# adaLN transformer block in raw Bass: semaphore waits around the modulation projections that share one PSUM bank with the attention output

A Trainium2 kernel in raw Bass, reviewed for correctness before it was run.

## The reference

~~~python
import numpy as np
import jax
import jax.numpy as jnp
def _softmax(x, axis=-1):
    return jax.nn.softmax(x, axis=axis)
def _gelu(x):
    return jax.nn.gelu(x, approximate=True)
def _silu(x):
    return jax.nn.silu(x)
def _sigmoid(x):
    return jax.nn.sigmoid(x)
def _layernorm(x, axis=-1, eps=1e-05):
    m = jnp.mean(x, axis=axis, keepdims=True)
    v = jnp.var(x, axis=axis, keepdims=True)
    return (x - m) / jnp.sqrt(v + eps)
def _scatter_add(tgt, idx, src, axis=0):
    return tgt.at[idx].add(src)
def _segment_sum(src, seg, n):
    return jax.ops.segment_sum(src, seg, n)
kernel_name = 'mk_adaln_d1_jaxref_r4_bde05e'
def setup_inputs(seed: int=0):
    np.random.seed(seed)
    _w = jnp.asarray
    def _L0_attn_setup():
        import jax, jax.numpy as jnp
        import numpy as np
        ROPE_THETA = 10000.0
        def _apply_rope(x, theta=ROPE_THETA):
            L, d_k = (x.shape[-2], x.shape[-1])
            inv_freq = 1.0 / theta ** (jnp.arange(0, d_k, 2, dtype=jnp.float32) / d_k)
            ang = jnp.arange(L, dtype=jnp.float32)[:, None] * inv_freq[None, :]
            ang = jnp.repeat(ang, 2, axis=-1)
            xr = x.reshape(x.shape[:-1] + (d_k // 2, 2))
            rot = jnp.stack((-xr[..., 1], xr[..., 0]), axis=-1).reshape(x.shape)
            return x * jnp.cos(ang) + rot * jnp.sin(ang)
        key = jax.random.key(seed)
        k1, k2, k3 = jax.random.split(key, 3)
        B, L, D = (2, 512, 512)
        std_qkv = np.sqrt(2.0 / (D + 3 * D)).astype(np.float32)
        std_o = np.sqrt(2.0 / (D + D)).astype(np.float32)
        return {'x': jax.random.normal(k1, (B, L, D), dtype=jnp.float32), 'W_qkv': jax.random.normal(k2, (3 * D, D), dtype=jnp.float32) * std_qkv, 'W_o': jax.random.normal(k3, (D, D), dtype=jnp.float32) * std_o}
    _L0_attn_in = _L0_attn_setup()
    def _L0_ffn_setup():
        import jax, jax.numpy as jnp
        import numpy as np
        TOP_K = 2
        key = jax.random.key(seed)
        k0, k1, k2, k3 = jax.random.split(key, 4)
        B, S, D, E, H = (4, 256, 512, 16, 256)
        x = jax.random.normal(k0, (B, S, D), jnp.float32) * 0.02
        Wg = jax.random.normal(k1, (E, D), jnp.float32) * 0.02
        balance_bias = jnp.zeros((E,), jnp.float32)
        W1 = jax.random.normal(k2, (E, D, H), jnp.float32) * 0.02
        W2 = jax.random.normal(k3, (E, H, D), jnp.float32) * 0.02
        return {'x': x, 'Wg': Wg, 'balance_bias': balance_bias, 'W1': W1, 'W2': W2}
    _L0_ffn_in = _L0_ffn_setup()
    _L0_c = _w((lambda *s: np.random.randn(*s).astype(np.float32) * 0.05)(4, 512))
    _L0_wmod = _w((lambda *s: np.random.randn(*s).astype(np.float32) * 0.05)(512, 6 * 512) * 512 ** (-0.5))
    _d = {'L0_attn_x': _L0_attn_in['x'], 'L0_attn_W_qkv': _L0_attn_in['W_qkv'], 'L0_attn_W_o': _L0_attn_in['W_o'], 'L0_ffn_Wg': _L0_ffn_in['Wg'], 'L0_ffn_balance_bias': _L0_ffn_in['balance_bias'], 'L0_ffn_W1': _L0_ffn_in['W1'], 'L0_ffn_W2': _L0_ffn_in['W2'], 'L0_c': _L0_c, 'L0_wmod': _L0_wmod}
    _x0 = _d['L0_attn_x']
    _d['L0_attn_x'] = jax.random.normal(jax.random.fold_in(jax.random.key(seed), 1), (4, 1024, 512), dtype=_x0.dtype)
    del _x0
    return _d
def reference(L0_attn_x, L0_attn_W_qkv, L0_attn_W_o, L0_ffn_Wg, L0_ffn_balance_bias, L0_ffn_W1, L0_ffn_W2, L0_c, L0_wmod):
    def _L0_attn_ref(x, W_qkv, W_o):
        import jax, jax.numpy as jnp
        import numpy as np
        ROPE_THETA = 10000.0
        def _apply_rope(x, theta=ROPE_THETA):
            L, d_k = (x.shape[-2], x.shape[-1])
            inv_freq = 1.0 / theta ** (jnp.arange(0, d_k, 2, dtype=jnp.float32) / d_k)
            ang = jnp.arange(L, dtype=jnp.float32)[:, None] * inv_freq[None, :]
            ang = jnp.repeat(ang, 2, axis=-1)
            xr = x.reshape(x.shape[:-1] + (d_k // 2, 2))
            rot = jnp.stack((-xr[..., 1], xr[..., 0]), axis=-1).reshape(x.shape)
            return x * jnp.cos(ang) + rot * jnp.sin(ang)
        B, L, D = x.shape
        H = 16
        dh = D // H
        qkv = jnp.einsum('bld,ed->ble', x, W_qkv)
        q, k, v = jnp.split(qkv, 3, axis=-1)
        q = q.reshape(B, L, H, dh).transpose(0, 2, 1, 3)
        k = k.reshape(B, L, H, dh).transpose(0, 2, 1, 3)
        v = v.reshape(B, L, H, dh).transpose(0, 2, 1, 3)
        q = _apply_rope(q)
        k = _apply_rope(k)
        scale = 1.0 / np.sqrt(dh).astype(np.float32)
        att = jnp.einsum('bhqd,bhkd->bhqk', q, k) * scale
        causal = jnp.tril(jnp.ones((L, L), dtype=bool))
        att = jnp.where(causal, att, -jnp.inf)
        p = jax.nn.softmax(att, axis=-1)
        y = jnp.einsum('bhqk,bhkd->bhqd', p, v)
        y = y.transpose(0, 2, 1, 3).reshape(B, L, D)
        return jnp.einsum('bld,ed->ble', y, W_o)
    def _L0_ffn_ref(x, Wg, balance_bias, W1, W2):
        import jax, jax.numpy as jnp
        import numpy as np
        TOP_K = 2
        B, S, D = x.shape
        E = Wg.shape[0]
        xf = x.reshape(-1, D)
        T = xf.shape[0]
        gate_logits = xf @ Wg.T
        gate_scores = jax.nn.sigmoid(gate_logits + balance_bias)
        topk_scores, topk_idx = jax.lax.top_k(gate_scores, TOP_K)
        topk_scores = topk_scores / (topk_scores.sum(-1, keepdims=True) + 1e-06)
        combine = jnp.zeros((T, E), xf.dtype).at[jnp.arange(T)[:, None], topk_idx].add(topk_scores)
        h = jax.nn.silu(jnp.einsum('td,edh->teh', xf, W1))
        out = jnp.einsum('teh,te,ehd->td', h, combine, W2)
        return out.reshape(B, S, D)
    x = L0_attn_x
    mod = (_silu(L0_c) @ L0_wmod).reshape(L0_c.shape[0], 6, 1, -1)
    sa, ca, ga, sb, cb, gb = (mod[:, 0], mod[:, 1], mod[:, 2], mod[:, 3], mod[:, 4], mod[:, 5])
    ga = (2 * (ga >= 0) - 1) * jnp.maximum(jnp.abs(ga), 0.25)
    gb = (2 * (gb >= 0) - 1) * jnp.maximum(jnp.abs(gb), 0.25)
    h = _layernorm(x, axis=-1) * (1 + ca) + sa
    x = x + ga * _L0_attn_ref(h, L0_attn_W_qkv, L0_attn_W_o)
    h = _layernorm(x, axis=-1) * (1 + cb) + sb
    x = x + gb * _L0_ffn_ref(h, L0_ffn_Wg, L0_ffn_balance_bias, L0_ffn_W1, L0_ffn_W2)
    return x
_drawn_inputs = setup_inputs
def setup_inputs(seed=0):
    import zlib
    import numpy as np
    out = dict(_drawn_inputs(seed))
    spreads = {'L0_ffn_balance_bias': (0.0, 0.8)}
    factors = {'L0_attn_W_qkv': 3.076,
     'L0_attn_W_o': 2.773,
     'L0_ffn_Wg': 4.448,
     'L0_ffn_W1': 4.239,
     'L0_ffn_W2': 4.152}
    for name, (base, spread) in spreads.items():
        noise = np.random.default_rng([zlib.crc32(name.encode()), seed]).standard_normal(out[name].shape)
        drawn = base * np.exp(spread * noise) if base else spread * noise
        out[name] = jnp.asarray(drawn.astype(out[name].dtype))
    for name, factor in factors.items():
        out[name] = (out[name] * factor).astype(out[name].dtype)
    return out
~~~

## The kernel before

This version failed with a data race:

~~~text
PsumBankConflict: PSUM bank conflict (core 0): DVE READ(y_ps) and the earlier PE WRITE(y_ps) both use PSUM bank 7, partitions 0-31, and nothing orders them: the earlier instruction is PE instruction #25 and engine DVE is only synchronized with PE instructions through #16. Two engines may not access one 2048-byte PSUM bank within the same 32-partition quadrant at the same time, reads included and whether or not their bytes overlap (here partitions 0-127 on PE and 0-127 on DVE): the bank is one single-ported RAM per partition and the hardware does not arbitrate. On trn2 the NEFF runs to completion and NRT reports TRAINIUM_NC_ERROR_TYPE_PSUM_COLLISION (NRT_EXEC_COMPLETED_WITH_ERR, code 1004), a colliding read can return corrupted data and a colliding Activation or DVE write is mostly dropped; measured for every pairing of a PE write, an Activation read or write and a DVE read or write in one block, clean across quadrants and across banks. Order the two with a semaphore wait, or put them on different banks. (neuron-cc's scheduler fences such pairs, in a pass concourse does not run; Tile serializes the accesses to each PSUM bank.)
Prior Instruction I-1159 :  PE Matmult out=[dt.float32@y_ps_set+24:[[512, 128], [1, 4]]] in=[dt.float32@c_den_set:[[16, 128], [1, 4]], dt.float32@prob_sum_set+256:[[2048, 128], [1, 128]]] start_tensor_calc=True stop_tensor_calc=False tile_size=(128, 128) tile_position=(0, 0) 
[cut]
~~~

Parts that the change does not touch are left out, as marked.

~~~python
import concourse.bass as bass
from concourse import mybir
from contextlib import ExitStack
B, L, D, H = 4, 1024, 512, 16
DH = D // H
E, F = 16, 256
P = 128
NT = L // P
TT = B * NT
C = D // P
HG = 4
G = H // HG
QC = 512
NQC = L // QC
EPS = 1e-5
SCALE = 1.0 / float(DH) ** 0.5
MROW = 3 * DH
STEPS = 24
GROUPS = B * G
BANKS = 7
PROBS = 4
PRIMED = 1
# ... lines 23 to 29 left out
PAIRS = [(qc, kt, hp) for qc in range(NQC) for kt in range(4 * (qc + 1)) for hp in range(2)]
CHUNK_END = {n: qc for n, (qc, kt, hp) in enumerate(PAIRS) if kt == 4 * qc + 3 and hp}
MAXES = [(h, qt, kc) for qt in range(NT) for h in range(HG) for kc in range(qt // 4 + 1)]
NM = len(MAXES)
HALF_MAXES = [sum(qt < 4 for h, qt, kc in MAXES), NM]
assert len(PAIRS) == STEPS and NM == 2 * STEPS
PROJECT = {project_step(i, t): (i, t) for i in range(GROUPS) for t in range(NT)}
TURN = {step + 2: it for step, it in PROJECT.items()}
NORM_A = {norm_step(b, t): (b, t) for b in range(B) for t in range(NT)}
NORM_B = {step + 1: bt for step, bt in NORM_A.items()}
NORM_C = {step + 2: bt for step, bt in NORM_A.items()}
MAX_FROM = {i: STEPS * (i - 1) + 1 for i in range(GROUPS)}
SCORE = {MAX_FROM[i] + m // 2: (i, m - m % 2) for i in range(GROUPS) for m in range(NM)}
MAX_COMBINE = {MAX_FROM[i] + HALF_MAXES[half] // 2: (i, half) for i in range(GROUPS) for half in range(2)}
MAX_TURN = {step + 1: ih for step, ih in MAX_COMBINE.items()}
TAKE = {STEPS * i + n + 1: (i, qc) for i in range(GROUPS) for n, qc in CHUNK_END.items()}
DEN = {step + 1: iq for step, iq in TAKE.items()}
SECOND = {second_step(b, t): (b, t) for b in range(B) for t in range(NT)}
SECOND_STAT = {step + 1: bt for step, bt in SECOND.items()}
SECOND_H = {step + 2: bt for step, bt in SECOND.items()}
SECOND_T = {step + 3: bt for step, bt in SECOND.items()}
SECOND_L = {step + 4: bt for step, bt in SECOND.items()}
STACK_OUT = {step: (i, t // 2) for step, (i, t) in TURN.items() if t % 2}
STACK_IN = {step + 1: ij for step, ij in STACK_OUT.items()}
LOAD_X = {step - 2: bt for step, bt in NORM_A.items()}
LOAD_W = {project_step(i, 0) - 10: i for i in range(2, GROUPS)}
LOAD_MOD2 = {STEPS * (G * b + G - 1): b for b in range(B)}
GATE_OUT = {step + 8 + n: (b, n) for step, b in LOAD_MOD2.items() for n in range(2)}
LOAD_RES = {step - 2: bt for step, bt in SECOND.items()}
FIRST_STEP, LAST_STEP = min(LOAD_X), max(SECOND_L)
MOD_COL = norm_step(0, 0) + 1
SPLIT = {MOD_COL: 0, -33: 1, -29: 2, -24: 3}
SPLIT_OUT = {-32: 0, -27: 1, -23: 2, -17: 3}
MOD_LOAD = {-36: 2, -35: 3, -26: 4, -20: 5}
MOD_ROW = {-30: 2, -25: 3, -19: 4, -13: 5}
MOD_OUT = {step + 2: k for step, k in MOD_ROW.items()}
FIXED = {-35 + 3 * n: (0, n) for n in range(1 + HG)} | {-9 + 3 * n: (1, n) for n in range(1 + HG)}
TIMELINE = range(FIRST_STEP, LAST_STEP + 1)
SUMS = [0 if kt == 0 else 2 if kt == 1 and qc == 0 else 1 for qc, kt, hp in PAIRS]
# ... lines 69 to 87 left out
RING = [use for step in TIMELINE for use in uses_of(step)]
# ... lines 89 to 100 left out
BANK, BEFORE = place_uses()
SLOTS = -(-(2 * B * L + E * (P - 1)) // P)
assert SLOTS % 4 == 0
SA, CA, GA, SB, CB, GB = range(6)
MB_S, MB_C = 0, 1
def adaln_block(nc, x, w_qkv_t, w_o_t, wg_t, bal, w1, w2, c_t, w_mod, ident, masks, rope, k_ones,
# ... lines 107 to 109 left out
    ALU, ACT, AX = mybir.AluOpType, mybir.ActivationFunctionType, mybir.AxisListType
    ds = bass.ds
    mod_dram = nc.dram_tensor("mod_dram", [6, B, D], f32, kind="Internal").ap()
    w_dram = nc.dram_tensor("w_dram", [2, G, P, C, 384], f32, kind="Internal").ap()
    x1_dram = nc.dram_tensor("x1_dram", [TT, P, D], f32, kind="Internal").ap()
    h2_dram = nc.dram_tensor("h2_dram", [TT * P, D], f32, kind="Internal").ap()
    x_tiles = x.rearrange("b (t p) d -> (b t) p d", p=P)
    ctx = ExitStack()
    with ctx:
        def sem(name):
            return ctx.enter_context(nc.semaphore(name))
# ... lines 121 to 124 left out
        def keep(name, shape, dt=f32):
            return ctx.enter_context(nc.sbuf_tensor(name, shape, dt))
        ident_f = keep("ident_f", [P, P])
        logits = keep("logits", [P, TT, E])
        with ExitStack() as part:
            def sb(name, shape, dt=f32):
                return part.enter_context(nc.sbuf_tensor(name, shape, dt))
# ... lines 132 to 169 left out
            ring = part.enter_context(nc.psum_tensor("ring", [P, BANKS, 512], f32))
            y_ps = part.enter_context(nc.psum_tensor("y_ps", [P, QC], f32))
# ... lines 172 to 190 left out
            masks_ready, fixed_rows = sem("masks_ready"), sem("fixed_rows")
            silu_step, mod_ps, mod_step, mod_ready, mod_out = (
                sem("silu_step"), sem("mod_ps"), sem("mod_step"), sem("mod_ready"), sem("mod_out"))
            mod2_in = sem("mod2_in")
            w_parts_in = [sem("w_parts_in0"), sem("w_parts_in1")]
# ... lines 196 to 217 left out
            PIECES = 6
            stack_dram = nc.dram_tensor("stack_dram", [GROUPS * G, P, 4, 2 * P], f32, kind="Internal").ap()
            with nc.Block() as block:
                @block.sync
                def _(sp):
# ... lines 223 to 272 left out
                    def load_mod(k):
                        if k >= 2:
                            sp.wait_ge(mod_ps, k - 1)
                        sp.dma_start(raw_mod[k % 2], w_mod[:, :, k, :]).then_inc(raw_mod_in[k % 2], 16)
                    def mod_row_out(k):
# ... lines 278 to 281 left out
                    sp.dma_start(ident_f[:, :], ident).then_inc(ident_in, 16)
                    load_mod(CA)
                    for step in TIMELINE:
                        if step == FIRST_STEP + 1:
# ... lines 286 to 315 left out
                def _(pe):
# ... lines 317 to 473 left out
                    def modulation_columns(k):
# ... lines 475 to 477 left out
                        for d in range(C):
                            for c in range(C):
                                at = (C * k + d) * B
                                mm = nc.tensor.matmul(y_ps[:, at:at + B], raw_mod[k][:, c, d * P:d * P + P], c_den[:, c, :],
                                                      start=(c == 0), stop=(c == C - 1))
                        mm.then_inc(mod_ps, 1)
                    def modulation_row(k):
                        pe.wait_ge(raw_mod_in[k % 2], 16 * (k // 2 + 1))
                        pe.wait_ge(mod_ready, k)
                        for c in range(C):
                            mm = nc.tensor.matmul(y_ps[0:B, :], c_den[:, c, :], raw_mod[k % 2][:, c, :],
                                                  start=(c == 0), stop=(c == C - 1))
                        mm.then_inc(mod_ps, 1)
                    pe.wait_ge(ident_in, 16)
                    for step in TIMELINE:
                        if step == MOD_COL:
                            modulation_columns(SA)
                            modulation_columns(CA)
                        if step in MOD_ROW:
                            modulation_row(MOD_ROW[step])
# ... lines 498 to 522 left out
                def _(act):
                    def exponentials(step):
# ... lines 525 to 527 left out
                        if step == 0:
                            act.wait_ge(mod_ps, 6)
                            act.wait_ge(w_split, G)
                        if step >= PROBS:
# ... lines 532 to 543 left out
                    def first_norm(b, t):
# ... lines 545 to 549 left out
                        for c in range(C):
                            nc.scalar.activation(turned[:, c, :], turned[:, c, :], ACT.Identity,
                                                 bias=mod_col[:, SA, c, b:b + 1], scale=mod_col[:, CA, c, b:b + 1])\
                                .then_inc(h_scaled, 1)
                        if b:
# ... lines 555 to 605 left out
                        nc.scalar.copy(h2_t[:, :, :].rearrange("p c n -> p (c n)"), ring[:, BANK[use], :])\
                            .then_inc(h2t_ready, 1)
                    def take_logits(b, t):
                        use = ("logits", b * NT + t)
                        act.wait_ge(logit_ps, b * NT + t + 1)
                        nc.scalar.copy(logits[:, b * NT + t, :], ring[:, BANK[use], 0:E]).then_inc(logit_ready, 1)
                    def load_raw_w(g):
                        act.dma_start(raw_w[g], w_qkv_t[:, :, 384 * g:384 * g + 384]).then_inc(raw_w_in[g], 16)
                    def high_weights(g):
                        act.wait_ge(raw_w_in[g], 16)
                        nc.scalar.copy(w_hi[g], raw_w[g]).then_inc(w_split_hi, 1)
                    load_raw_w(0)
                    nc.scalar.preload_act_table_set("natural_log_exp_and_others")
                    act.wait_ge(c_in, 16)
                    nc.scalar.activation(c_exp[:, :, :], c_sb[:, :, :], ACT.Exp, scale=-1.0).then_inc(silu_step, 1)
                    for step in TIMELINE:
                        if 0 <= step < STEPS * GROUPS:
                            exponentials(step)
                        if step in NORM_B:
                            normalise(*NORM_B[step])
                        if step in SPLIT:
                            high_weights(SPLIT[step])
                        if step == MOD_COL:
                            for g in range(1, G):
                                load_raw_w(g)
                        if step in NORM_C:
                            first_norm(*NORM_C[step])
                        if step in TURN:
                            high_parts(*TURN[step])
                        if step in MAX_TURN:
                            rows_of_max(*MAX_TURN[step])
                        if step in SECOND_T:
                            second_turned(*SECOND_T[step])
                        if step in SECOND_L:
                            take_logits(*SECOND_L[step])
                        if step in TAKE:
                            take_output(*TAKE[step])
                        if step in DEN:
                            logarithm(*DEN[step])
                            reciprocal(*DEN[step])
                        if step in PROJECT:
                            values_of(*PROJECT[step])
                @block.vector
                def _(dve):
                    def maximum(i, m):
                        h, qt, kc = MAXES[m]
                        use = ("max", NM * i + m)
                        width = min((qt + 1) * P - kc * 512, 512)
                        which, t = (0, qt) if qt < 4 else (1 + kc, qt - 4)
                        dve.wait_ge(s_ps, NM * i + m + 1)
                        if m == 0 and i:
                            dve.wait_ge(parts_of_max, 4 * i - 2)
                        if m == HALF_MAXES[0] and i:
                            dve.wait_ge(neg_all_ready, i)
                        nc.vector.tensor_reduce(neg_max[:, which, t, h:h + 1], ring[:, BANK[use], 0:width], AX.X, ALU.max,
                                                negate=True).then_inc(s_max, 1)
                    def parts_of_shift(i, half):
                        u = 2 * i + half
                        neg = neg_all[:, :, :] if half else neg_max[:, 0, :, :]
                        dve.wait_ge(s_max, NM * i + HALF_MAXES[half])
                        if half:
                            if i:
                                dve.wait_ge(parts_of_max, 4 * i)
                            nc.vector.tensor_tensor(neg, neg_max[:, 1, :, :], neg_max[:, 2, :, :], ALU.min)\
                                .then_inc(neg_all_ready, 1)
                            dve.wait_ge(neg_all_ready, i + 1)
                        if u:
                            dve.wait_ge(max_ps, u)
                        nc.vector.tensor_copy(max_tok[:, :, MROW:MROW + 2 * HG:2].bitcast(f32r), neg)\
                            .then_inc(parts_of_max, 1)
                        dve.wait_ge(parts_of_max, 2 * u + 1)
                        nc.vector.tensor_tensor(max_tok[:, :, MROW + 1:MROW + 2 * HG:2], neg,
                                                max_tok[:, :, MROW:MROW + 2 * HG:2], ALU.subtract).then_inc(parts_of_max, 1)
                    def scale_output(i, qc):
                        use = ("den", 2 * i + qc)
                        cols = slice(qc * QC, qc * QC + QC)
                        dve.wait_ge(y_ready, 2 * i + qc + 1)
                        dve.wait_ge(den_exp, 2 * i + qc + 1)
                        nc.vector.tensor_tensor(y_t[:, i % G, cols], y_t[:, i % G, cols], ring[:, BANK[use], :], ALU.mult)\
                            .then_inc(y_scaled, 1)
                    def statistics(b, t):
                        u = b * NT + t
                        if u >= 2:
                            dve.wait_ge(rstd_ready, u - 1)
                        dve.wait_ge(x_in_s[u % 2], 16 * (u // 2 + 1))
                        nc.vector.bn_stats(stats[:, u % 2, :], x_in[:, u % 2, :]).then_inc(stat_step, 1)
                        wait_apart(dve, stat_step, u + 1)
                        nc.vector.bn_aggr(mean_var[:, u % 2, :], stats[:, u % 2, :]).then_inc(stat_ready, 1)
                    def low_norm(b, t):
                        u = b * NT + t
                        use = ("norm", u)
                        cols = slice(t * P, t * P + P)
                        dve.wait_ge(ht_hi, u + 1)
                        nc.vector.tensor_tensor(h_lo[:, :, cols], ring[:, BANK[use], :].rearrange("p (c n) -> p c n", c=C),
                                                h_hi[:, :, cols].bitcast(f32), ALU.subtract).then_inc(ht_lo, 1)
                    def low_parts(i, t):
                        use = ("turn", NT * i + t)
                        cols = slice(t % 2 * P, t % 2 * P + P)
                        dve.wait_ge(parts_hi, NT * i + t + 1)
                        nc.vector.tensor_tensor(parts[:, 1:4:2, cols],
                                                ring[:, BANK[use], 0:2 * P].rearrange("p (s n) -> p s n", s=2),
                                                parts[:, 0:4:2, cols].bitcast(f32), ALU.subtract)\
                            .then_inc(parts_lo, 1)
                    def rope(i, t):
                        u = NT * i + t
                        use = ("project", u)
                        dve.wait_ge(v_ready, u + 1)
                        if u >= 2:
                            dve.wait_ge(turn_ps, u - 1)
                        if u:
                            dve.wait_ge(roped, u)
                        qk = ring[:, BANK[use], 0:256].rearrange("p (s h d) -> p s h d", s=2, d=DH)
                        nc.vector.tensor_tensor(rope_a[:, t % 2, :].rearrange("p (s h d) -> p s h d", s=2, d=DH), qk,
                                                trig[:, 0, :, t, :].unsqueeze(2).to_broadcast([P, 2, HG, DH]),
                                                ALU.mult).then_inc(rope_terms, 1)
                        for half in range(2):
                            lo, src = 16 * half, 16 * (1 - half)
                            nc.vector.tensor_tensor(
                                rope_b[:, :].rearrange("p (s h d) -> p s h d", s=2, d=DH)[:, :, :, lo:lo + 16],
                                qk[:, :, :, src:src + 16],
                                trig[:, 1, :, t, lo:lo + 16].unsqueeze(2).to_broadcast([P, 2, HG, 16]),
                                ALU.mult).then_inc(rope_terms, 1)
                    def sum_probs(step):
                        i, n = divmod(step, STEPS)
                        qc, kt, hp = PAIRS[n]
                        q0 = max(0, kt * P - qc * QC)
                        now, total = probs[:, step % PROBS, :, :], prob_sum[:, hp, :, :]
                        if kt == 1:
                            then = probs[:, (step - 2) % PROBS, :, :]
                            dve.wait_ge(exp_ready, step - 1)
                            if i or qc:
                                dve.wait_ge(den_ps, 2 * i + qc)
                            if q0:
                                nc.vector.tensor_copy(total[:, :, 0:q0], then[:, :, 0:q0]).then_inc(summed[1], 1)
                        else:
                            then = total
                            dve.wait_ge(summed[1], sums_upto(step - 2))
                        dve.wait_ge(exp_ready, step + 1)
                        nc.vector.tensor_tensor(total[:, :, q0:QC], then[:, :, q0:QC], now[:, :, q0:QC], ALU.add)\
                            .then_inc(summed[1], 1)
                    def add_residual(b, t):
                        u = b * NT + t
                        use = ("out", u)
                        dve.wait_ge(o_ps, u + 1)
                        dve.wait_ge(res_in[u % 2], 16 * (u // 2 + 1))
                        nc.vector.tensor_tensor(x1[:, u % 2, :], ring[:, BANK[use], :], x1[:, u % 2, :], ALU.add)\
                            .then_inc(x1_ready, 1)
                    def second_statistics(b, t):
                        u = b * NT + t
                        dve.wait_ge(x1_ready, u + 1)
                        if u >= 2:
                            dve.wait_ge(rstd2_ready, u - 1)
                        nc.vector.bn_stats(stats2[:, u % 2, :], x1[:, u % 2, :]).then_inc(stat2_step, 1)
                        wait_apart(dve, stat2_step, u + 1)
                        nc.vector.bn_aggr(mean_var2[:, u % 2, :], stats2[:, u % 2, :]).then_inc(stat2_ready, 1)
                    def second_normalise(b, t):
                        u = b * NT + t
                        if t == 0:
                            dve.wait_ge(mod2_in, 32 * (b + 1))
                        if u:
                            dve.wait_ge(h2_out, 16 * u)
                            dve.wait_ge(h2t_ps, u)
                        dve.wait_ge(stat2_ready, u + 1)
                        nc.vector.scalar_tensor_tensor(out=h2[:, :], in0=x1[:, u % 2, :],
                                                       scalar=mean_var2[:, u % 2, 0:1], in1=mod_b[:, MB_C, :],
                                                       op0=ALU.subtract, op1=ALU.mult).then_inc(x_hat2, 1)
                        dve.wait_ge(rstd2_ready, u + 1)
                        dve.wait_ge(x_hat2, u + 1)
                        nc.vector.scalar_tensor_tensor(out=h2[:, :], in0=h2[:, :],
                                                       scalar=rstd2[:, u % 2, 1:2], in1=mod_b[:, MB_S, :],
                                                       op0=ALU.mult, op1=ALU.add).then_inc(h2_ready, 1)
                    def low_weights(g):
                        dve.wait_ge(w_split_hi, g + 1)
                        nc.vector.tensor_tensor(w_lo[g], raw_w[g], w_hi[g].bitcast(f32), ALU.subtract).then_inc(w_split, 1)
                    def modulation_columns(k):
                        dve.wait_ge(mod_ps, k + 1)
                        ps = y_ps[:, C * B * k:C * B * k + C * B].rearrange("p (c b) -> p c b", b=B)
                        if k == CA:
                            nc.vector.tensor_scalar_add(mod_col[:, k, :, :], ps, 1.0).then_inc(mod_ready, 1)
                        else:
                            nc.vector.tensor_copy(mod_col[:, k, :, :], ps).then_inc(mod_ready, 1)
                    def modulation_row(k):
                        dve.wait_ge(mod_ps, k + 1)
                        row, ps = mod_row[k], y_ps[0:B, :]
                        if k == CB:
                            nc.vector.tensor_scalar_add(row, ps, 1.0).then_inc(mod_ready, 1)
                        elif k == SB:
                            nc.vector.tensor_copy(row, ps).then_inc(mod_ready, 1)
                        else:
                            step = 0 if k == GA else 3
                            if k == GB:
                                dve.wait_ge(mod_ready, k)
                            sign, size = mod_sign, mod_size
                            nc.vector.tensor_scalar(sign, ps, 0.0, 2.0, ALU.is_ge, ALU.mult).then_inc(mod_step, 1)
                            nc.vector.tensor_scalar(size, ps, -1.0, None, ALU.mult).then_inc(mod_step, 1)
                            dve.wait_ge(mod_step, step + 2)
                            nc.vector.scalar_tensor_tensor(out=size, in0=size, scalar=0.25, in1=ps,
                                                           op0=ALU.max, op1=ALU.max).then_inc(mod_step, 1)
                            dve.wait_ge(mod_step, step + 3)
                            nc.vector.scalar_tensor_tensor(out=row, in0=sign, scalar=-1.0, in1=size,
                                                           op0=ALU.add, op1=ALU.mult).then_inc(mod_ready, 1)
                    nc.vector.memset(max_tok[:, :, :], 0.0)
                    dve.wait_ge(silu_step, 1)
                    nc.vector.tensor_scalar_add(c_den[:, :, :], c_exp[:, :, :], 1.0).then_inc(silu_step, 1)
                    dve.wait_ge(silu_step, 2)
                    nc.vector.reciprocal(c_exp[:, :, :], c_den[:, :, :]).then_inc(silu_step, 1)
                    dve.wait_ge(silu_step, 3)
                    nc.vector.tensor_tensor(c_den[:, :, :], c_exp[:, :, :], c_sb[:, :, :], ALU.mult)\
                        .then_inc(silu_step, 1)
                    for step in TIMELINE:
                        if step == MOD_COL:
                            modulation_columns(SA)
                            modulation_columns(CA)
                        if step in SPLIT:
                            low_weights(SPLIT[step])
                        if step == MOD_COL + 2:
                            dve.wait_ge(const_in, 64)
                            nc.vector.tensor_copy(masks_b[:, :, :], masks_f).then_inc(masks_ready, 1)
                            nc.vector.tensor_copy(ident_b[:, :], ident_f[:, :]).then_inc(masks_ready, 1)
                        if step in MOD_ROW:
                            modulation_row(MOD_ROW[step])
                        if 0 <= step - 1 < STEPS * GROUPS and SUMS[(step - 1) % STEPS] and step % 2 == 0:
                            sum_probs(step - 1)
                        if step in SCORE:
                            maximum(SCORE[step][0], SCORE[step][1])
                        if step in MAX_COMBINE:
                            parts_of_shift(*MAX_COMBINE[step])
                        if step in NORM_A:
                            statistics(*NORM_A[step])
                        if step in SECOND_STAT:
                            second_statistics(*SECOND_STAT[step])
                        if step in SECOND_H:
                            second_normalise(*SECOND_H[step])
                        if step in NORM_C:
                            low_norm(*NORM_C[step])
                        if step in TURN:
                            low_parts(*TURN[step])
                        if step in SECOND:
                            add_residual(*SECOND[step])
                        if step in SCORE:
                            maximum(SCORE[step][0], SCORE[step][1] + 1)
                        if step in DEN:
                            scale_output(*DEN[step])
                        if step in PROJECT:
                            rope(*PROJECT[step])
                @block.gpsimd
                def _(pool):
                    def first_deviation(b, t):
                        u = b * NT + t
                        wait_apart(pool, stat_ready, u + 1)
                        if u >= 2:
                            pool.wait_ge(x_hat_ready, u - 1)
                        nc.gpsimd.tensor_scalar(rstd[:, u % 2, 0:1], mean_var[:, u % 2, 1:2], EPS, None, ALU.add)\
                            .then_inc(rstd_step, 1)
                        pool.wait_ge(rstd_step, u + 1)
                        nc.gpsimd.tensor_tensor(rstd[:, u % 2, 1:2], rstd[:, u % 2, 0:1], neg_half[:, :], ALU.pow)\
                            .then_inc(rstd_pow, 1)
                        pool.wait_ge(rstd_pow, u + 1)
                        nc.gpsimd.tensor_scalar(rstd[:, u % 2, 2:3], mean_var[:, u % 2, 0:1], rstd[:, u % 2, 1:2], -1.0,
                                                ALU.mult, ALU.mult).then_inc(rstd_ready, 1)
                    def second_deviation(b, t):
                        u = b * NT + t
                        wait_apart(pool, stat2_ready, u + 1)
                        nc.gpsimd.tensor_scalar(rstd2[:, u % 2, 0:1], mean_var2[:, u % 2, 1:2], EPS, None, ALU.add)\
                            .then_inc(rstd2_step, 1)
                        pool.wait_ge(rstd2_step, u + 1)
                        nc.gpsimd.tensor_tensor(rstd2[:, u % 2, 1:2], rstd2[:, u % 2, 0:1], neg_half[:, :], ALU.pow)\
                            .then_inc(rstd2_ready, 1)
                    def sum_probs(step):
                        i, n = divmod(step, STEPS)
                        qc, kt, hp = PAIRS[n]
                        q0 = max(0, kt * P - qc * QC)
                        now, total = probs[:, step % PROBS, :, :], prob_sum[:, hp, :, :]
                        if kt == 1:
                            then = probs[:, (step - 2) % PROBS, :, :]
                            pool.wait_ge(exp_ready, step - 1)
                            if i or qc:
                                pool.wait_ge(den_ps, 2 * i + qc)
                            if q0:
                                nc.gpsimd.tensor_copy(total[:, :, 0:q0], then[:, :, 0:q0]).then_inc(summed[0], 1)
                        else:
                            then = total
                            pool.wait_ge(summed[0], sums_upto(step - 2))
                        pool.wait_ge(exp_ready, step + 1)
                        nc.gpsimd.tensor_tensor(total[:, :, q0:QC], then[:, :, q0:QC], now[:, :, q0:QC], ALU.add)\
                            .then_inc(summed[0], 1)
                    def gate_out_weights(b, n):
                        if n == 0:
                            pool.wait_ge(gate_in, 16 * (b + 1))
                            pool.wait_ge(w_out_in, 16 * (b + 1))
                        part = w_out[:, 2 * n:2 * n + 2, :]
                        nc.gpsimd.tensor_tensor(part, part, x1[:, 1:2, :].to_broadcast([P, 2, D]), ALU.mult)\
                            .then_inc(w_out_gated, 1)
                    def rope_sum(i, t):
                        u = NT * i + t
                        pool.wait_ge(rope_terms, 3 * (u + 1))
                        nc.gpsimd.tensor_tensor(rope_a[:, t % 2, :], rope_a[:, t % 2, :], rope_b[:, :], ALU.add)\
                            .then_inc(roped, 1)
                    def weights_out(g):
                        pool.wait_ge(w_split, g + 1)
                        for k, split in enumerate((w_hi, w_lo)):
                            pool.dma_start(w_dram[k, g, :, :, :], split[g].bitcast(f32)).then_inc(w_split_out, 16)
                    def fix_rows(parity, n):
                        if (parity, n) == (1, 0):
                            pool.wait_ge(w_split_out, 16 * 2 * G)
                        if n == 0:
                            nc.gpsimd.memset(stack_t[MROW:P, parity, 0, :, :].bitcast(u32), 0).then_inc(fixed_rows, 1)
                        else:
                            pool.wait_ge(const_in, 64)
                            nc.gpsimd.tensor_copy(stack_t[MROW:P, parity, 1, n - 1, :],
                                                  k_ones_sb[MROW:P, n - 1:n].to_broadcast([P - MROW, L]))\
                                .then_inc(fixed_rows, 1)
                    nc.gpsimd.memset(neg_half[:, :], -0.5)
                    nc.gpsimd.memset(ones[:, :], 1.0)
                    for step in TIMELINE:
                        if step in NORM_A:
                            first_deviation(*NORM_A[step])
                        if step in SPLIT_OUT:
                            weights_out(SPLIT_OUT[step])
                        if step in FIXED:
                            fix_rows(*FIXED[step])
                        if step in SECOND_STAT:
                            second_deviation(*SECOND_STAT[step])
                        if step in GATE_OUT:
                            gate_out_weights(*GATE_OUT[step])
                        if 0 <= step < STEPS * GROUPS and SUMS[step % STEPS] and step % 2 == 0:
                            sum_probs(step)
                        if step in PROJECT:
                            rope_sum(*PROJECT[step])
        y_dram = nc.dram_tensor("y_dram", [2 * TT * P + SLOTS * P, D], f32, kind="Internal").ap()
        with ExitStack() as part:
            def sb(name, shape, dt=f32):
                return part.enter_context(nc.sbuf_tensor(name, shape, dt))
            def ps(name, shape):
                return part.enter_context(nc.psum_tensor(name, shape, f32))
            TE = TT * E
            w1_sb = sb("w1_sb", [P, E, C, F])
            w2_sb = sb("w2_sb", [P, E, F // P, D])
            weight = sb("weight", [P, TT, 2])
            expert_of = sb("expert_of", [1, SLOTS], i32)
            rows_of = sb("rows_of", [P, 2, SLOTS], i32)
            gb_b = sb("gb_b", [P, B, D])
            w_in = [sem("w1_in"), sem("w2_in")]
            tab_in, filled, gb_in = sem("tab_in"), sem("filled"), sem("gb_in")
            r_dve, r_act, r_pe, pos_ready, r_last = (
                sem("r_dve"), sem("r_act"), sem("r_pe"), sem("pos_ready"), sem("r_last"))
            row_selected, tile_selected, ids_ps = sem("row_selected"), sem("tile_selected"), sem("ids_ps")
            with ExitStack() as inner:
                def tmp(name, shape, dt=f32):
                    return inner.enter_context(nc.sbuf_tensor(name, shape, dt))
                bal_b = tmp("bal_b", [P, E])
# ... lines 957 to 986 left out
                before_ps = inner.enter_context(nc.psum_tensor("before_ps", [P, E, TT], f32))
                all_ps = inner.enter_context(nc.psum_tensor("all_ps", [P, E, TT], f32))
                tok_ps = inner.enter_context(nc.psum_tensor("tok_ps", [P, SLOTS], f32))
# ... lines 990 to 1112 left out
            EARLY = 12
# ... lines 1114 to 1130 left out
            with ExitStack() as inner:
                def ips(name, shape):
                    return inner.enter_context(nc.psum_tensor(name, shape, f32))
# ... lines 1134 to 1136 left out
                LAST = 2
# ... lines 1138 to 1146 left out
                with nc.Block() as block:
                    @block.gpsimd
                    def _(pool):
# ... lines 1150 to 1163 left out
                        LAG = 6
# ... lines 1165 to 1266 left out
            DEPTH = 8
# ... lines 1268 to 1346 left out
def kernel(**inputs):
# ... lines 1348 to 1354 left out
    aps = {name: nc.dram_tensor(name, a.shape, _mybir.dt.from_np(a.dtype), kind="ExternalInput").ap()
           for name, a in arrays.items()}
    out = nc.dram_tensor("out", [B, L, D], _mybir.dt.float32, kind="ExternalOutput").ap()
# ... lines 1358 to 1361 left out
~~~

## The change

The block computes its adaLN modulation inside the same step timeline as normalisation, projection and attention, so the small projections need no PSUM bank of their own. The shift and scale columns for the first norm are built side by side in `y_ps`. VectorE copies them to `mod_col`, and the four remaining rows then pass through the same bank one at a time. The edit makes both VectorE column copies wait until TensorE has finished both column sets, so the two engines take turns on the bank.

~~~diff
--- before.py
+++ after.py
@@ -777,9 +777,9 @@
                     def low_weights(g):
                         dve.wait_ge(w_split_hi, g + 1)
                         nc.vector.tensor_tensor(w_lo[g], raw_w[g], w_hi[g].bitcast(f32), ALU.subtract).then_inc(w_split, 1)
                     def modulation_columns(k):
-                        dve.wait_ge(mod_ps, k + 1)
+                        dve.wait_ge(mod_ps, CA + 1)
                         ps = y_ps[:, C * B * k:C * B * k + C * B].rearrange("p (c b) -> p c b", b=B)
                         if k == CA:
                             nc.vector.tensor_scalar_add(mod_col[:, k, :, :], ps, 1.0).then_inc(mod_ready, 1)
                         else:
~~~

## The check

The check is the build for the chip, then a run in the instruction-level simulator with its race detector on. The run must end, and the outputs must be finite and agree with the reference within bounds. The ways it can end:

A. it passes
B. a data race: two accesses to the same memory (SBUF, PSUM or DRAM) that nothing orders, a PSUM bank conflict among them
C. a semaphore race: a wait that different increments can meet, or an increment or clear that is not ordered with a wait and can change what the wait sees
D. deadlock or hang: instructions wait on each other for ever, whether the build finds the cycle, the simulator stops, or the run times out
E. NaN or inf turns up in an output or on the way
F. wrong values: finite, but they differ from the reference by more than the check allows
G. a read of memory that was never written or still holds another tile's data, or an access out of bounds
H. the build refuses the kernel: no space, an operand or instruction that the hardware rules do not allow, or a check of the builder such as low-precision accumulation
I. the chip stops the program with an error

## The review, before the run

**The reported conflict.** SA takes 16 matmuls (`d` 0..3 by `c` 0..3), which are PE #1 to #16. CA takes #17 to #32. The tool names PE #25, writing `y_ps` column 24. That is `(C*1+2)*B`, so k=CA, d=2, c=0. The old wait `mod_ps >= 1` covered only #16, which matches "synchronized with PE instructions through #16". Different columns do not help, because the Trainium skill's PSUM page makes bank × quadrant the unit of collision.

`dve.wait_ge(mod_ps, CA + 1)` is a wait for 2. Each PE column call ends in one `mm.then_inc(mod_ps, 1)` on its last matmul, so 2 means #32 is done. Both DVE copies now follow every column write.

**Deadlock from the stronger wait.** PE runs both column calls back to back at `MOD_COL`. The three lines that open the PE function are not shown. The old report shows a CA matmul already executed and unordered with DVE's SA read, so CA cannot be waiting for `mod_ready`. Its data comes from `load_mod(CA)`, which SP issues before the timeline and without a wait, since `k < 2`. `c_den` needs only the SiLU chain, which ACT and DVE issue before the timeline. No cycle.

**Next writes to the bank.**
- PE row 2 waits `mod_ready >= 2`, which is both column copies.
- Rows 3, 4 and 5 wait 3, 4 and 5. Each DVE row adds exactly one `mod_ready`, on its last instruction.
- DVE row k waits `mod_ps >= k+1`, and PE cannot start row k+1 before `mod_ready` reaches k+1. The overlap that columns had does not arise for rows.
- The GA and GB rows read `ps` three times. The waits on `mod_step` (2 and 3, then 5 and 6) put those reads before the final increment.

**Handover of `y_ps` to attention.** The last DVE read of modulation data is at step -13, and attention starts at step 0. No wait for `mod_ready >= 6` is visible on PE. PE score matmuls for the maxima run from step -23 and reuse ring banks that DVE frees through `s_max`. Such a wait near step 0 covers earlier DVE work. The omitted PE code must confirm it; this is the place that deserves the least trust.

**`raw_mod` reuse.** `sp.wait_ge(mod_ps, k - 1)` frees `raw_mod[0]` for k=2 after SA and `raw_mod[1]` for k=3 after CA. Later loads follow the row two before. The counts `16 * (k // 2 + 1)` are 32 and 48, and each reload follows PE's consumption of the previous load. `raw_mod[1]` lies in `prob_sum`. Sums wait on `exp_ready`, and ACT waits `mod_ps >= 6` at step 0, so the alias is closed.

**Accumulation bits.** Each column group finishes its four matmuls before the next `start`. A later start clears bits but keeps completed data, so SA survives the CA groups. Rows are single groups.

**Layout and values.** Column `(C*k+d)*B+b` matches the `(c b)` view into `mod_col[:, k, :, :]`. CA, CB get +1. The gate is `(2*(g>=0)-1)*max(-g, 0.25, g)`, as in the reference. VectorE takes only one PSUM tensor input in each instruction.

**Other ring readers.** `rope` waits `v_ready`, `low_norm` waits `ht_hi`, `low_parts` waits `parts_hi`, and `scale_output` waits `den_exp`. These waits put DVE behind ACT on shared banks.

**Semaphores.** `mod_ps` is raised only by PE and `mod_ready` only by DVE, both in program order. No wait can be met by a different increment.

**Residual risk.** The earlier run stopped near the start of the timeline, so the remaining modulation rows, weight splits and aliases were not exercised by it. `mod_row`, `mod_sign` and the split weights live in buffers whose definitions are omitted. `weights_out` issues DMAs on one semaphore, and the only visible wait on it is the full total.

Chances: A 70%, B 12%, C 4%, D 4%, E 1%, F 5%, G 2%, H 1%, I 1%.

Forecast: A

## The result

The version failed with a data race.

~~~text
RaceCondition: Serialization hazard (Pool instruction with Q7 core 6 writing SBUF partitions 96-111 then Pool instruction with Q7 core 0 writing SBUF partitions 96-111): the earlier instruction is Pool instruction #17 and engine Pool is only synchronized with Pool instructions through #16 when the current instruction issues; two Q7 cores both reading, or both writing, the same 16 SBUF partitions at the same time can corrupt data and hang the Pool engine (seen on trn2 hardware). Make the Pool engine wait for the earlier instruction's completion before it issues the current one.
Earlier instruction:
I-17160 :  PL TensorScalarPtr wait:S[rstd_pow]>=3 out=[dt.float32@rstd_set+2:[[6, 128], [1, 1]]] in=[dt.float32@mean_var_set:[[4, 128], [1, 1]], dt.float32@rstd_set+1:[[6, 128], [1, 1]], -1] op0=AluOpType.mult reverse0=False op1=AluOpType.mult reverse1=False apply_transpose=False is_tensor_scalar_addr=False is_scalar_tensor_tensor=False is_tensor_tensor_scan=False negate_second_output=False  update:S[rstd_ready]++1
Current instruction:
I-17161 :  PL Memset out=[dt.uint32@stack_t_set+1572864:[[16384, 32], [1, 4096]]] mode=Const constant=0  update:S[fixed_rows]++1
~~~

## The repair

A later version passed the same check. Against the failing version:

~~~diff
--- before.py
+++ after.py
@@ -57,19 +57,19 @@
 GATE_OUT = {step + 8 + n: (b, n) for step, b in LOAD_MOD2.items() for n in range(2)}
 LOAD_RES = {step - 2: bt for step, bt in SECOND.items()}
 FIRST_STEP, LAST_STEP = min(LOAD_X), max(SECOND_L)
 MOD_COL = norm_step(0, 0) + 1
 SPLIT = {MOD_COL: 0, -33: 1, -29: 2, -24: 3}
 SPLIT_OUT = {-32: 0, -27: 1, -23: 2, -17: 3}
 MOD_LOAD = {-36: 2, -35: 3, -26: 4, -20: 5}
 MOD_ROW = {-30: 2, -25: 3, -19: 4, -13: 5}
 MOD_OUT = {step + 2: k for step, k in MOD_ROW.items()}
-FIXED = {-35 + 3 * n: (0, n) for n in range(1 + HG)} | {-9 + 3 * n: (1, n) for n in range(1 + HG)}
+FIXED = {-35 + 3 * n: (0, n) for n in range(1 + HG)} | {-9 + 2 * n: (1, n) for n in range(1 + HG)}
 TIMELINE = range(FIRST_STEP, LAST_STEP + 1)
 SUMS = [0 if kt == 0 else 2 if kt == 1 and qc == 0 else 1 for qc, kt, hp in PAIRS]
 def sums_upto(step):
     i, n = divmod(step, STEPS)
     return sum(SUMS[n % 2::2]) * i + sum(SUMS[n % 2:n + 1:2])
 def sums_reading(step):
     return sums_upto(step if PAIRS[step % STEPS][1] else step + 2)
 def uses_of(step):
     uses = [("columns", 2 * step), ("columns", 2 * step + 1)] if 0 <= step < STEPS * GROUPS else []
@@ -899,37 +899,40 @@
                     def rope_sum(i, t):
                         u = NT * i + t
                         pool.wait_ge(rope_terms, 3 * (u + 1))
                         nc.gpsimd.tensor_tensor(rope_a[:, t % 2, :], rope_a[:, t % 2, :], rope_b[:, :], ALU.add)\
                             .then_inc(roped, 1)
                     def weights_out(g):
                         pool.wait_ge(w_split, g + 1)
                         for k, split in enumerate((w_hi, w_lo)):
                             pool.dma_start(w_dram[k, g, :, :, :], split[g].bitcast(f32)).then_inc(w_split_out, 16)
-                    def fix_rows(parity, n):
+                    def fix_rows(step, parity, n):
+                        pool.wait_ge(rstd_ready, sum(s <= step for s in NORM_A))
+                        pool.wait_ge(roped, sum(s < step for s in PROJECT))
                         if (parity, n) == (1, 0):
                             pool.wait_ge(w_split_out, 16 * 2 * G)
                         if n == 0:
                             nc.gpsimd.memset(stack_t[MROW:P, parity, 0, :, :].bitcast(u32), 0).then_inc(fixed_rows, 1)
                         else:
                             pool.wait_ge(const_in, 64)
                             nc.gpsimd.tensor_copy(stack_t[MROW:P, parity, 1, n - 1, :],
                                                   k_ones_sb[MROW:P, n - 1:n].to_broadcast([P - MROW, L]))\
                                 .then_inc(fixed_rows, 1)
+                        pool.wait_ge(fixed_rows, (1 + HG) * parity + n + 1)
                     nc.gpsimd.memset(neg_half[:, :], -0.5)
                     nc.gpsimd.memset(ones[:, :], 1.0)
                     for step in TIMELINE:
                         if step in NORM_A:
                             first_deviation(*NORM_A[step])
                         if step in SPLIT_OUT:
                             weights_out(SPLIT_OUT[step])
                         if step in FIXED:
-                            fix_rows(*FIXED[step])
+                            fix_rows(step, *FIXED[step])
                         if step in SECOND_STAT:
                             second_deviation(*SECOND_STAT[step])
                         if step in GATE_OUT:
                             gate_out_weights(*GATE_OUT[step])
                         if 0 <= step < STEPS * GROUPS and SUMS[step % STEPS] and step % 2 == 0:
                             sum_probs(step)
                         if step in PROJECT:
                             rope_sum(*PROJECT[step])
         y_dram = nc.dram_tensor("y_dram", [2 * TT * P + SLOTS * P, D], f32, kind="Internal").ap()
~~~

## Which parts matter

Each of these was run through the same check:

- only the part of the repair at lines 66 to 66 (from `FIXED = {-35 + 3 * n: (0, n) for n in range(1 + HG)} | {-9 + 3 * n: (1`) of the failing version: failed with a data race, as before
- only the part of the repair at lines 918 to 918 (from `nc.gpsimd.memset(neg_half[:, :], -0.5)`) of the failing version: failed with a data race, as before
- the repair without its part at lines 66 to 66 (from `FIXED = {-35 + 3 * n: (0, n) for n in range(1 + HG)} | {-9 + 3 * n: (1`) of the failing version: passed the check
- the repair without its part at lines 918 to 918 (from `nc.gpsimd.memset(neg_half[:, :], -0.5)`) of the failing version: failed with a data race, as before

## Why

**The fault is on Pool, and the edit does not touch it.** The edit changes one VectorE wait. The hazard lies between two Pool instructions that stood in the version before as well. That run stopped earlier, at the PSUM conflict.

**The two instructions.** The earlier one is the third instruction of `first_deviation`, the `tensor_scalar` into `rstd[:, u % 2, 2:3]`. Its wait is `rstd_pow>=3`, and the code waits for `u + 1`, so `u` is 2. That agrees with the output at `rstd_set+2`, slot 0. It covers all 128 partitions.

The later one is `nc.gpsimd.memset(stack_t[MROW:P, parity, 0, :, :].bitcast(u32), 0)`. `MROW = 3 * DH` is 96, so it covers partitions 96 to 127. The printed offset 1572864 is 96 × 16384. This is parity 0, which `FIXED` places at step -35.

**Why they race.** The two write different tensors. The objection is that two Q7 cores write the same 16 partitions at once. By the message, core 6 writes partitions 96-111 in the full-width instruction, and core 0 writes them in the memset that starts at 96. Core 0 can finish its small share of the first and start the memset while core 6 is still at work. Nothing in `fix_rows(0, 0)` prevents this:
- the only wait in front of its memset is under `(1, 0)`;
- the last wait Pool passed, `rstd_pow >= 3`, covers the power before #17, not #17 itself, hence "through #16".

**What removes it.** `pool.wait_ge(rstd_ready, sum(s <= step for s in NORM_A))` waits for every `first_deviation` issued so far. That call precedes `fix_rows` within a step, which is why the test is `<=`. Three calls have run by then, so the value is 3, reached by the increment on #17.

`pool.wait_ge(roped, sum(s < step for s in PROJECT))` does the same for `rope_sum`, which comes last in a step, so the test is `<`. The changed signature and call only carry `step` in.

The closing `pool.wait_ge(fixed_rows, (1 + HG) * parity + n + 1)` guards the other direction. It holds back the next full-width Pool instruction until the 32-partition one is done. Its values run 1 to 5 and then 6 to 10, one per increment.

**What the runs decide.** The closing wait is the part at line 918.
- Alone it failed with a data race; it leaves the printed pair unordered.
- The repair without it also failed with a data race, so the waits in front do not suffice.
- The `FIXED` spacing at line 66 failed alone, and the repair without it passed. It is not part of the cure.

These are waits on the producers' completion semaphores, so they cure the ordering and do not merely quiet the check.

**Not settled.** The spacing moves the last fixed rows from steps 0 and 3 to -3 and -1, before Pool's first `sum_probs` at step 2. With the old spacing no wait in `fix_rows` names `summed[0]`, yet that run passed. `project_step` and `norm_step` are left out, so what orders that pair cannot be counted here. Whether the `rstd_ready` and `roped` waits are each needed was not run. The tool texts of the partial runs are not shown.

**The edit itself worked.** The PSUM conflict did not come back, and the passing version keeps `CA + 1`.

## On a chip

It can fail there, by the tool message: two Q7 cores writing the same 16 partitions at once "can corrupt data and hang the Pool engine (seen on trn2 hardware)". The Trainium skill's GPSIMD Engine Reference supports the overlap, since it says consecutive Pool instructions are no barrier between cores, but the harm it describes is a stale read. No chip run of this kernel is shown.

## The review in hindsight

The review forecast A and gave B 12%. Its reading of the edited line held: the later passing version keeps it.

It fell short at "The earlier run stopped near the start of the timeline, so the remaining modulation rows, weight splits and aliases were not exercised by it." That is the right observation, but it was turned into a short list, and Pool's own instructions were not on it. The review has no section on Pool against Pool at all. Whether program order on Pool is enough was not asked.

The printed code showed the missing order. `fix_rows` for `(0, 0)` issues a memset on `stack_t[MROW:P, ...]` with no wait, right behind full-width Pool work, and nothing after it on Pool waits on `fixed_rows` either. A change of partition range from 0-127 to 96-127 on Pool was the cue.

One point could not be had from the skill pages. They give core 6 the partitions 96-111 for ordinary work, and they show core 0 reaching them only under extended addressing. That the memset is served there by core 0 comes from the message.

The place the review trusted least, the handover of `y_ps` to attention, is not what the run reported, and the repair leaves it alone.

## What to carry to other kernels

When a detector stops at its first report, a repair of that report says nothing about the code, on any engine, that the run had not reached; review that code as if it were new. On Pool, look for neighbouring instructions that cover different partition ranges: program order does not order the Q7 cores, and here they raced even though they wrote different tensors. Check for a completion wait or an explicit drain on both sides of the narrow instruction, and that the one in front covers every earlier Pool instruction that can still be running; in the runs above, a wait on one side alone still failed.
